# A change to a kernel

A Trainium2 kernel in raw Bass. Each change is traced through the code before it is run; then its result is given, and at the end why.

## The inputs

From the reference program:

~~~python
kernel_name = 'mk_conv_attn_hybrid_d2_conv_nhwc256_8cb289'
~~~

The reference program's inputs, by name, type and shape:

~~~text
x: float32 [8, 32, 32, 256]
L0_conv_conv_w: float32 [3, 3, 256, 192]
L0_conv_conv_b: float32 [192]
L0_conv_qkv_w: float32 [256, 192]
L0_conv_qkv_b: float32 [192]
L0_conv_attn_w: float32 [64, 64]
L0_conv_attn_b: float32 [64]
L0_conv_key_rel_w: float32 [63, 8]
L0_conv_key_rel_h: float32 [63, 8]
L1_attn_W_q: float32 [256, 128]
L1_attn_W_k: float32 [256, 128]
L1_attn_W_v: float32 [256, 128]
L1_attn_W_o: float32 [128, 256]
L1_attn_b_o: float32 [256]
L1_ffn_Wr: float32 [256, 8]
L1_ffn_br: float32 [8]
L1_ffn_W1: float32 [8, 256, 512]
L1_ffn_b1: float32 [8, 512]
L1_ffn_W2: float32 [8, 512, 256]
L1_ffn_b2: float32 [8, 256]
L1_ffn_gamma: float32 [256]
L1_ffn_beta: float32 [256]
~~~

## The kernel

This version passes the check below. Parts that the changes do not touch are left out, as marked.

~~~python
import concourse.bass as bass
from concourse import mybir
from contextlib import ExitStack
f32 = mybir.dt.float32
f32r = mybir.dt.float32r
ALU = mybir.AluOpType
ACT = mybir.ActivationFunctionType
AX = mybir.AxisListType
P = 128
B, H, W, C = 8, 32, 32, 256
TOK = H * W
TT = TOK // P
KC = C // P
NH, DH = 8, 8
DK = NH * DH
CONV_OUT = C - DK
TAPS = 9
HP, WP = H + 2, W + 2
HALF = TOK // 2
GROUPS = 2
HG = NH // GROUPS
REL = 2 * W - 1
GN_SIZE = 8
U = 128
E, F, TOPK = 8, 512, 2
FC = F // P
FIRST = B // 2
def bits(ap):
    return ap.bitcast(f32)
def make_identity(nc, pool, ident, made):
    nc.gpsimd.memset(ident, 0.0)
    pool.drain()
    nc.gpsimd.affine_select(out=ident, in_=ident, compare_op=ALU.not_equal, fill=1.0, base=0,
                            pattern=[[-1, P]], channel_multiplier=1).then_inc(made, 1)
def newton(nc, dve, rstd, var, tmp):
    nc.vector.tensor_tensor(tmp, rstd, rstd, ALU.mult)
    dve.drain()
    nc.vector.tensor_tensor(tmp, tmp, var, ALU.mult)
    dve.drain()
    nc.vector.tensor_scalar(tmp, tmp, -0.5, 1.5, ALU.mult, ALU.add)
# ... lines 41 to 47 stand in the diff
        ident = sb("c_ident", [P, P])
        gavg = sb("c_gavg", [P, P])
        fold = sb("c_fold", [P, DK])
        w_st = bits(hl[:]).rearrange("p a b n -> p (a b n)")[:, 0:KC * TAPS * CONV_OUT].rearrange(
            "p (k t o) -> p k t o", k=KC, t=TAPS)
# ... lines 53 to 71 left out
        st6 = sb("c_st6", [P, KC, 2, 6])
# ... lines 73 to 78 left out
        rstd = sb("c_rstd", [P, KC])
        tmp = sb("c_tmp", [P, KC])
# ... lines 81 to 84 left out
        vT = sb("c_vT", [P, TOK])
        va = sb("c_va", [P, TT, NH, 32])
        acc = [ctx.enter_context(nc.psum_tensor(f"c_acc{i}", [P, HALF], f32)) for i in range(4)]
        wide = [ctx.enter_context(nc.psum_tensor(f"c_wide{i}", [P, TOK], f32)) for i in range(2)]
        w_loaded, w_split, consts = sem("c_w_loaded"), sem("c_w_split"), sem("c_consts")
        w0_high, w0_split = [sem(f"c_w0_high{k}") for k in range(KC)], sem("c_w0_split")
        kr_loaded, rows_loaded, masks = sem("c_kr_loaded"), sem("c_rows_loaded"), sem("c_masks")
        x_loaded, x_turned, xT_ready = sem("c_x_loaded"), sem("c_x_turned"), sem("c_xT_ready")
# ... lines 93 to 102 left out
        UNITS = [("kq", 0), ("conv0", 0), ("kq", 1), ("conv0", 1), ("v", 0), ("conv1", 0), ("v", 1), ("conv1", 1)]
# ... lines 104 to 108 left out
        before = lambda b: FIRST * len(UNITS) + (b - FIRST) * len(UNITS_REL) if later(b) else b * len(UNITS)
# ... lines 110 to 128 left out
        with nc.Block() as block:
# ... lines 130 to 384 left out
            def _(pe):
                def turn(p, first=False):
# ... lines 387 to 437 left out
                def image(b, s, prefetch):
# ... lines 439 to 450 left out
                    for t in range(TT):
                        m = nc.tensor.matmul(wide[1][:, t * DK:(t + 1) * DK], vT[:, t * P:(t + 1) * P], fold[:],
                                             start=True, stop=True)
                    m.then_inc(va_turned, 1)
                for free in unit_read:
                    pe.sem_inc(free, 1)
                pe.sem_inc(va_turned, 1)
                pe.wait_ge(consts, 2)
                turn(0, first=True)
# ... lines 460 to 466 stand in the diff
    ROW_Q = 2 * W + H
    ROW_M = ROW_Q + 3 * DH
    with ExitStack() as ctx:
        sb = lambda name, shape, dt=f32: ctx.enter_context(nc.sbuf_tensor(name, shape, dt))
        sem = lambda name: ctx.enter_context(nc.semaphore(name))
        ident = sb("a_ident", [P, P])
        ones_hot = sb("a_ones_hot", [P, HALF])
        qf = [sb(f"a_qf{i}", [P, HG, 2, TOK], f32r) for i in range(BUFS - 1)]
        qf.append(q_all[:].rearrange("p (h a) n -> p h a n", a=2))
        kf = [sb(f"a_kf{i}", [P, HG, TOK], f32r) for i in range(BUFS - 1)]
# ... lines 477 to 482 left out
        max_loaded = [sem(f"a_max_loaded{h}") for h in range(HG)]
# ... lines 484 to 486 left out
        out_ready, out_stored = sem("a_out_s"), sem("a_out_stored")
# ... lines 488 to 503 left out
        def all_groups(eng, period):
            steps = (NG - 3) // BUFS
# ... lines 506 to 542 left out
        def first_pass_maxima(dve, n, whole, only=None):
# ... lines 544 to 562 left out
        def first_pass(pe, n, j, whole, s, half, va_after=0):
# ... lines 564 to 574 left out
        LAST = B - FIRST
        RELS = [(wh, g) for g in range(GROUPS) for wh in range(2)]
# ... lines 577 to 584 left out
        rel_stored = [sem(f"a_rel_stored{r}") for r in range(len(RELS))]
# ... lines 586 to 589 left out
        with (nc.sbuf_tensor("a_hl", [P, 2, LAST, TOK], f32r) as own_hl, nc.psum_tensor("a_rel0", [P, 4, LAST, W], f32) as r0,
              nc.psum_tensor("a_rel1", [P, 4, LAST, W], f32) as r1, nc.psum_tensor("a_rel2", [P, 4, LAST, W], f32) as r2,
              nc.psum_tensor("a_rel3", [P, 4, LAST, W], f32) as r3, nc.Block() as block):
# ... lines 593 to 595 left out
            def _(sp):
                load_queries(sp, 0, 0)
                sp.wait_ge(built[0], 1)
                load_keys(sp, 0, 0)
                sp.wait_ge(first_stored, 32 * len(RELS))
                load_queries(sp, 1, 1)
                sp.wait_ge(built[1], 1)
                load_keys(sp, 1, 1)
                for r, (wh, g) in enumerate(RELS):
                    sp.wait_ge(rel_lo, RU * (r + 1))
                    for part in range(2):
                        sp.dma_start(rel_d[FIRST:B, g, wh, part].rearrange("b p n -> p b n"), bits(hl[r % 2][:, part])).then_inc(rel_stored[r], 16)
                maxima(sp, 0, 0, True)
                for stored in rel_stored:
                    sp.wait_ge(stored, 32)
            @block.gpsimd
            def _(pool):
                nc.gpsimd.memset(ones_hot[:], 0.0)
                pool.drain()
                xs, ys = [[0, H // 2], [-1, W]], [[-1, H // 2], [0, W]]
                for base, pattern in ((ROW_W[0], xs), (ROW_W[1], xs), (ROW_H[0], ys), (ROW_H[1], ys), (ROW_M, [[0, HALF]])):
                    nc.gpsimd.affine_select(out=ones_hot[:], in_=ones_hot[:], compare_op=ALU.not_equal, fill=1.0, base=-base,
                                            pattern=pattern, channel_multiplier=1)
                    pool.drain()
                nc.gpsimd.sem_inc(made, 1)
                make_identity(nc, pool, ident[:], made)
            @block.scalar
            def _(act):
                for r, (wh, g) in enumerate(RELS):
                    if r == 1:
                        act.wait_ge(made, 1)
                        for h in range(HG):
                            last = nc.scalar.activation(kf[1][:, h].rearrange("p (a n) -> p a n", a=2), both_halves, ACT.Copy)
                        last.then_inc(built[1], 1)
                        act.wait_ge(first_stored, 32 * len(RELS))
                    elif r:
                        act.wait_ge(rel_stored[r - 2], 32)
                    for n in range(RU):
                        act.wait_ge(rel_done, r * RU + n + 1)
                        nc.scalar.activation(rel_target(hl[r % 2][:, 0], wh, n), rel_ps[n % BANKS][:], ACT.Copy).then_inc(rel_hi, 1)
            @block.vector
            def _(dve):
                dve.wait_ge(made, 1)
                for h in range(HG):
                    last = nc.vector.tensor_copy(kf[0][:, h].rearrange("p (a n) -> p a n", a=2), both_halves)
                last.then_inc(built[0], 1)
                for what, i, n in order:
                    if what == "rel":
                        dve.wait_ge(rel_hi, i * RU + n + 1)
                        wh = RELS[i][0]
                        nc.vector.tensor_tensor(rel_target(hl[i % 2][:, 1], wh, n), rel_ps[n % BANKS][:],
                                                rel_target(bits(hl[i % 2][:, 0]), wh, n), ALU.subtract).then_inc(rel_lo, 1)
                    elif what == "logits":
                        logits_max(dve, 0, n, 0, n)
                    else:
                        first_pass_maxima(dve, 0, True, i)
            @block.tensor
            def _(pe):
                for what, i, n in order:
                    if what == "rel":
# ... lines 656 to 658 left out
                        for j in range(4):
                            c = 4 * n + j
                            q = q_all[:, FIRST:B, c::W] if wh == 0 else q_all[:, FIRST:B, c * W:(c + 1) * W]
                            for k, bdp in enumerate((bd_hi, bd_lo)):
                                m = nc.tensor.matmul(rel_ps[n % BANKS][:, j], bdp[:, wh, g, HG * (W - 1 - c):HG * (2 * W - 1 - c)], q,
# ... lines 664 to 667 left out
                        pe.wait_ge(made, 2)
                        pe.wait_ge(loaded[0], 16 * (LOADS - 1))
                    for half in range(2):
                        if what == "logits":
                            logits(pe, 0, 0, n, 0, n, half)
# ... lines 673 to 678 stand in the diff
        st = [ctx.enter_context(nc.psum_tensor(f"a_st{i}", [P, HALF], f32)) for i in range(2)]
        pv = ctx.enter_context(nc.psum_tensor("a_pv", [P, TOK], f32))
        with nc.Block() as block:
            @block.sync
            def _(sp):
# ... lines 684 to 691 left out
                def load_v(n, j):
                    sp.dma_start(va[j][:].rearrange("p t h c -> p (t h c)"), va_d.rearrange("b g p c -> (b g) p c")[n]).then_inc(loaded[j], 16)
# ... lines 694 to 700 left out
                def store(n):
                    sp.wait_ge(out_ready, n * 2 + 4)
                    sp.dma_start(att_d.rearrange("b g p n -> (b g) p n")[n], out[:]).then_inc(out_stored, 16)
                sp.sem_inc(out_stored, 16)
                for n in range(BUFS - 1):
                    load_v(n, n)
                sp.dma_start(bits(kf[BUFS - 1][:]).rearrange("p h (a n) -> p (h a) n", a=2),
                             ones_hot[:].rearrange("p (a n) -> p a n", a=1).to_broadcast([P, 2 * HG, HALF])).then_inc(built[BUFS - 1], 16)
# ... lines 709 to 714 stand in the diff
                    cols = slice(half * HALF, (half + 1) * HALF)
                    act.wait_ge(pv_done, n * 2 * TT + 2 * TT + 3 + half)
                    if half == 0:
                        act.wait_ge(out_stored, n * 16 + 16)
                    nc.scalar.activation(out[:, cols], pv[:, cols], ACT.Copy).then_inc(out_ready, 1)
                def period(n, j, more, ahead):
                    for u in range(NS):
                        t, h, half = u // (2 * HG), u // 2 % HG, u % 2
                        act.wait_ge(st_done, n * NS + u + 1)
                        if h == half == 0:
                            act.wait_ge(pv_done, n * 2 * TT + 2 * t + 2)
                        nc.scalar.activation(probs[:, t % 2, h, half * HALF:(half + 1) * HALF], st[half][:], ACT.Exp
                                             ).then_inc(exp_done, 1)
                        if u in (3, 7) and not (isinstance(n, int) and n == 0):
                            copy_out(n - 1, u // 4)
                all_groups(act, period)
                for half in range(2):
                    copy_out(NG - 1, half)
            @block.vector
            def _(dve):
                def period(n, j, more, ahead):
                    if more:
                        first_pass_maxima(dve, n + 1, ahead)
                all_groups(dve, period)
            @block.tensor
            def _(pe):
# ... lines 741 to 748 left out
                def weighted(n, j, t, half):
# ... lines 750 to 753 left out
                    if t == 0:
                        pe.wait_ge(out_ready, n * 2 + half + 1)
# ... lines 756 to 773 left out
                                for half in range(2):
                                    first_pass(pe, n + 1, (j + 1) % BUFS, ahead, step, half)
                pe.sem_inc(exp_done, 2)
                pe.sem_inc(pv_done, 4)
                pe.sem_inc(out_ready, 2)
# ... lines 779 to 785 stand in the diff
        sem = lambda name: ctx.enter_context(nc.semaphore(name))
        QT = TT // 2
        ident = sb("b_ident", [P, P])
        wp = sb("b_wp", [P, GROUPS, DK])
        pb = sb("b_pb", [P, 1])
        w_st = sb("b_w_st", [P, KC, 3, U])
        w_hi, w_lo = sb("b_w_hi", [P, KC, 3, U], f32r), sb("b_w_lo", [P, KC, 3, U], f32r)
        wo = sb("b_wo", [P, C])
        bo = sb("b_bo", [P, C])
# ... lines 795 to 799 left out
        st6, mv = sb("b_st6", [P, QT, 6]), sb("b_mv", [P, QT, 2])
        var, rstd, tmp, shift = (sb(f"b_{n}", [P, 2, QT]) for n in ("var", "rstd", "tmp", "shift"))
# ... lines 802 to 813 left out
        t_sb = [sb(f"b_t{j}", [P, QT, C]) for j in range(2)]
# ... lines 815 to 821 left out
        consts, proj_loaded, w_loaded, w_split = sem("b_consts"), sem("b_proj_loaded"), sem("b_w_loaded"), sem("b_w_split")
# ... lines 823 to 829 left out
        var_ready, rstd_ready, shift_ready, u_ready, res_ready = (sem(f"b_{n}_s") for n in ("var", "rstd", "shift", "u", "res"))
# ... lines 831 to 876 left out
        half = lambda j: slice(j * HALF, (j + 1) * HALF)
# ... lines 878 to 880 left out
        by_tile = lambda ap: ap.rearrange("p (t c) -> p t c", t=2)
        by_chunk = lambda ap: ap.rearrange("p (c n) -> p c n", c=KC)
        with nc.Block() as block:
# ... lines 884 to 979 left out
            def _(pool):
                nc.gpsimd.memset(wp[:], 0.0).then_inc(consts, 1)
                make_identity(nc, pool, ident[:], consts)
                def run(steps):
                    for what, k, n, s in steps:
                        if what == "proj":
                            pool.wait_ge(att_loaded[k], n * (16 * (1 + GROUPS)) + 16 * (1 + GROUPS))
                            nc.gpsimd.tensor_tensor(att[k][:], att[k][:], rsb[k][:], ALU.mult).then_inc(norm_ready, 1)
                        if what == "apply":
                            x1 = xb[s][:, k * QT:(k + 1) * QT, :]
                            pool.wait_ge(u_ready, n * 2 + k + 1)
                            nc.gpsimd.tensor_tensor(x1, x1, u[:], ALU.add)
                            pool.drain()
                            pool.wait_ge(w_loaded, 16 * 5)
                            nc.gpsimd.tensor_tensor(x1, x1, bo_all, ALU.add).then_inc(res_ready, 1)
                bo_all = bo[:].rearrange("p (a c) -> p a c", a=1).to_broadcast([P, QT, C])
                all_images(pool, run)
# ... lines 997 to 1141 left out
            def _(pe):
                def run(steps):
                    for what, k, n, s in steps:
# ... lines 1145 to 1215 left out
                        elif what == "turn":
                            pe.wait_ge(v_ready, n * 2 + k // 2 + 1)
                            pe.wait_ge(c_read, n * NCS + c_at("turn", k) + 1)
                            for t in range(2):
                                for c in range(KC):
                                    m = nc.tensor.transpose(by_chunk(c_ps[:])[:, c, tile(t)], v2[:, (2 * k + t) % QT, tile(c)], ident[:])
                            m.then_inc(c_done, 1)
                pe.sem_inc(exp_done, 1)
                pe.sem_inc(pT_ready, 1)
                pe.sem_inc(o_read, 1)
                pe.sem_inc(a_read, 1)
                pe.sem_inc(b_read, 1)
                pe.sem_inc(c_read, 1)
# ... lines 1229 to 1235 stand in the diff
        sem = lambda name: ctx.enter_context(nc.semaphore(name))
        parts = sb("r2_parts", [P, B, KC, TT // 2])
        vm = sb("r2_vm", [P, KC, B])
        wr = sb("r2_wr", [P, KC, E])
        br = sb("r2_br", [B, E])
        ones = sb("r2_ones", [B, B])
        lg, rw, scale = sb("r2_lg", [B, E]), sb("r2_rw", [B, E]), sb("r2_scale", [B, E])
        nmax, total = sb("r2_nmax", [B, 1]), sb("r2_total", [B, 1])
        best, idx = sb("r2_best", [B, 8]), sb("r2_idx", [B, 8], mybir.dt.uint32)
        wts = sb("r2_wts", [B, TOPK])
# ... lines 1246 to 1250 left out
        with nc.Block() as block:
            @block.sync
            def _(sp):
                sp.dma_start(parts[:].rearrange("p b c f -> p b (c f)"), vsum_d.rearrange("b p c f -> p b (c f)")).then_inc(loaded, 16)
                sp.dma_start(wr[:], w_r.rearrange("(c p) e -> p c e", p=P)).then_inc(loaded, 16)
                sp.dma_start(br[:], b_r.rearrange("(a e) -> a e", a=1).to_broadcast([B, E])).then_inc(loaded, 16)
                sp.wait_ge(chosen, 1)
                sp.dma_start(wts_d, wts[:]).then_inc(stored, 16)
                sp.dma_start(idx_d, idx[:, 0:TOPK]).then_inc(stored, 16)
                sp.wait_ge(stored, 32)
            @block.scalar
            def _(act):
                for i, (out, in_) in enumerate(((rw, lg), (rw, lg), (wts, best[:, 0:TOPK]))):
                    act.wait_ge(max_ready, i + 1)
                    nc.scalar.activation(out[:], in_ if i == 2 else in_[:], ACT.Exp, bias=nmax[:], accum_out=total[:]
                                         ).then_inc(exp_ready, 1)
            @block.vector
            def _(dve):
# ... lines 1269 to 1295 left out
                softmax(wts[:], best[:, 0:TOPK], 2).then_inc(chosen, 1)
            @block.tensor
            def _(pe):
                pe.wait_ge(vm_ready, 1)
                for c in range(KC):
                    m = nc.tensor.matmul(logits[:], vm[:, c, :], wr[:, c, :], start=c == 0, stop=c == KC - 1)
                m.then_inc(logits_done, 1)
# ... lines 1303 to 1309 stand in the diff
        sem = lambda name: ctx.enter_context(nc.semaphore(name))
# ... lines 1311 to 1326 stand in the diff
        b2w = [sb(f"x_b2w{s}", [P, KC]) for s in range(2)]
        vT = [sb(f"x_vT{s}", [P, KC, TOK]) for s in range(2)]
# ... lines 1329 to 1351 stand in the diff
                steps.append(("hidden", k, b, s))
                if k >= LATE:
                    steps.append(("expert", k - LATE, b, s))
                elif before:
                    steps.append(("expert", UNITS - LATE + k, b - 1, 1 - s))
# ... lines 1357 to 1385 stand in the diff
                out_v = out.rearrange("b h w c -> b (h w) c").rearrange("b (t p) c -> b p t c", p=P)
                t_v = t_d.rearrange("b (t p) c -> b p t c", p=P)
                def load_tokens(n, s, first=False):
                    if not first:
                        sp.wait_ge(z_ready, n * 2)
                        sp.nop(nofuse=True)
                    sp.dma_start(vT[s][:], vT_d[n].rearrange("c p n -> p c n")).then_inc(v_loaded, 16)
                    sp.dma_start(wts[s][:], wts_d[n].rearrange("(a k) -> a k", a=1).to_broadcast([P, TOPK])).then_inc(small_loaded, 16)
                def load_experts(n, s, first=False):
                    sp.dma_start(idx[:], idx_d[n].rearrange("(a k) -> a k", a=1)).then_inc(idx_loaded, 16)
                    if first:
                        load_tokens(n, s, first)
                    sp.wait_ge(idx_loaded, n * 16 + 16)
# ... lines 1399 to 1411 stand in the diff
                        for k, e in enumerate(chosen):
                            sp.dma_start(b1_sb[s][:, k], b1[e].rearrange("(c p) -> p c", p=P)).then_inc(small_loaded, 16)
                            sp.dma_start(b2_sb[s][:, k], b2[e].rearrange("(c p) -> p c", p=P)).then_inc(small_loaded, 16)
                def load_t(n, j, first=False):
                    if not first:
                        sp.wait_ge(out_stored, n * 32 + j * 16)
                        sp.nop(nofuse=True)
                    sp.dma_start(t_sb[:], t_v[n, :, j * HT:(j + 1) * HT, :]).then_inc(t_loaded, 16)
                def store(n, j):
                    sp.wait_ge(out_ready, n * 2 + j + 2)
                    sp.nop(nofuse=True)
                    sp.dma_start(out_v[n, :, j * HT:(j + 1) * HT, :], t_sb[:]).then_inc(out_stored, 16)
# ... lines 1424 to 1432 left out
                load_t(0, 0, first=True)
                sp.dma_start(gam[:], gamma.rearrange("(a c) -> a c", a=1).to_broadcast([P, C])).then_inc(rows_loaded, 16)
                sp.dma_start(bet[:], beta.rearrange("(a c) -> a c", a=1).to_broadcast([P, C])).then_inc(rows_loaded, 16)
                image(0, 0, False, True)
                with sp.Fori(1, B - 2, 2) as b:
                    image(b, 1, True, True)
                    image(b + 1, 0, True, True)
                image(B - 1, 1, True, False)
                store(B - 1, 1)
# ... lines 1442 to 1463 stand in the diff
            def _(act):
                def run(steps):
                    for what, k, n, s in steps:
                        if what == "split":
# ... lines 1468 to 1540 stand in the diff
                def run(steps):
                    for what, k, n, s in steps:
# ... lines 1543 to 1588 stand in the diff
def build(nc, a, out):
    def scratch(name, shape, dt=f32):
        return nc.dram_tensor(name, shape, dt, kind="Internal").ap()
    mixT_d = scratch("mixT_d", (B, KC, P, TOK))
    kq_d = scratch("kq_d", (B, GROUPS, 2, 2, HG * DH, TOK))
    rel_d = scratch("rel_d", (B, GROUPS, 2, 2, P, TOK))
    va_d = scratch("va_d", (B, GROUPS, P, TT * HG * 32))
    att_d = scratch("att_d", (B, GROUPS, P, TOK))
    rsum_d = scratch("rsum_d", (B, GROUPS, HG, TOK))
    t_d = scratch("t_d", (B, TOK, C))
    vT_d = scratch("vT_d", (B, KC, P, TOK))
    vsum_d = scratch("vsum_d", (B, P, KC, TT // 2))
    wts_d, idx_d = scratch("wts_d", (B, TOPK)), scratch("idx_d", (B, TOPK), mybir.dt.uint32)
    with (nc.sbuf_tensor("shared", [P, 2, FIRST, TOK], f32r) as shared,
          nc.sbuf_tensor("q_all", [P, B, TOK], f32r) as q_all,
          nc.sbuf_tensor("bd_hi", [P, 2, GROUPS, REL * HG], f32r) as bd_hi,
          nc.sbuf_tensor("bd_lo", [P, 2, GROUPS, REL * HG], f32r) as bd_lo,
          nc.semaphore("rel_first_stored") as first_stored):
# ... lines 1607 to 1627 left out
~~~

## The check

Each version is built for the chip and then run in the instruction-level simulator with its race detector on. The run must end, and the outputs must be finite and agree with the reference within bounds. A version can fail by a data race, a semaphore race, a deadlock, NaN or inf, wrong values, a read of memory that it has not written, or a refusal by the build. The simulator fills memory that was never written with NaN and refuses most reads of bytes that still belong to an earlier tile. The race detector takes semaphore waits and drains, with what follows from them, as order. Queue order serves between TensorE's matmuls and transposes, except in the row-tile case below; on another engine it does not order a compute instruction's write after an earlier compute instruction's read, whatever the distance. It also counts as data races, when nothing orders them, two engines on one PSUM bank and 32-partition quadrant, reads included; two matmuls from different row tiles of one tiling mode into one bank and quadrant; and two Pool instructions in which different Q7 cores both read or both write the same 16 partitions, the cores being counted from each operand's start partition. A wait on an engine's compute instruction covers its earlier compute instructions. Most reads of SBUF or PSUM bytes last written under another tensor's name are refused, padding included.

## Change 1, to the kernel above

~~~diff
--- before.py
+++ after.py
@@ -41,7 +41,7 @@
     dve.drain()
     nc.vector.tensor_tensor(rstd, rstd, tmp, ALU.mult)
     dve.drain()
-def conv_phase(nc, x, conv_w, conv_b, qkv_w, qkv_b, rel_w, rel_h, q_all, bd_hi, bd_lo, hl, rel_stored, mixT_d, kq_d, rel_d, va_d):
+def convolutions(nc, x, conv_w, conv_b, qkv_w, qkv_b, rel_w, rel_h, q_all, bd_hi, bd_lo, hl, rel_stored, mixT_d, kq_d, rel_d, va_d):
     with ExitStack() as ctx:
         sb = lambda name, shape, dt=f32: ctx.enter_context(nc.sbuf_tensor(name, shape, dt))
         sem = lambda name: ctx.enter_context(nc.semaphore(name))
@@ -460,7 +460,7 @@
                 group_mean(0)
                 group_dev(0)
                 all_images(pe, image)
-def attention_phase(nc, q_all, bd_hi, bd_lo, shared, first_stored, kq_d, rel_d, va_d, att_d):
+def attention(nc, q_all, bd_hi, bd_lo, shared, first_stored, kq_d, rel_d, va_d, att_d, w1, w2, w_d):
     NG = B * GROUPS
     BUFS = 3
     ROW_W, ROW_H = (0, W), (2 * W, 2 * W + H // 2)
@@ -673,6 +673,9 @@
                         else:
                             first_pass(pe, 0, 0, True, i, half, va_after=16)
         kf.append(sb(f"a_kf{BUFS - 1}", [P, HG, TOK], f32r))
+        w_st = sb("a_w_st", [P, F])
+        w_hi, w_lo = bd_hi[:].rearrange("p w g n -> p (w g n)")[:, 0:F], bd_lo[:].rearrange("p w g n -> p (w g n)")[:, 0:F]
+        w_loaded, w_split, w_stored = sem("a_w_loaded"), sem("a_w_split"), sem("a_w_stored")
         va = [sb(f"a_va{i}", [P, TT, HG, 32]) for i in range(BUFS)]
         probs = bits(shared[:])
         out = sb("a_out", [P, TOK])
@@ -709,6 +712,29 @@
                 all_groups(sp, period)
                 store(NG - 1)
                 sp.wait_ge(out_stored, 16 * (NG + 1))
+            @block.gpsimd
+            def _(pool):
+                w1_v = w1.rearrange("e (c p) f -> e c p f", p=P)
+                w2_v = w2.rearrange("e (h c p) d -> e h p c d", h=2, p=P)
+                for e in range(E):
+                    for i in range(4):
+                        n = 4 * e + i
+                        if n:
+                            pool.wait_ge(w_split, n)
+                        if i < 2:
+                            pool.dma_start(w_st[:], w1_v[e, i]).then_inc(w_loaded, 16)
+                        else:
+                            pool.dma_start(w_st[:].rearrange("p (c d) -> p c d", c=2), w2_v[e, i - 2]).then_inc(w_loaded, 16)
+                        pool.wait_ge(w_loaded, 16 * (n + 1))
+                        if n:
+                            pool.wait_ge(w_stored, 32 * n)
+                        nc.gpsimd.tensor_copy(w_hi, w_st[:])
+                        pool.drain()
+                        nc.gpsimd.tensor_tensor(w_lo, w_st[:], bits(w_hi), ALU.subtract).then_inc(w_split, 1)
+                        pool.wait_ge(w_split, n + 1)
+                        for part, buf in enumerate((w_hi, w_lo)):
+                            pool.dma_start(w_d[e, :, i, part], bits(buf)).then_inc(w_stored, 16)
+                pool.wait_ge(w_stored, 32 * 4 * E)
             @block.scalar
             def _(act):
                 def copy_out(n, half):
@@ -779,7 +805,7 @@
                 all_groups(pe, period)
                 for half in range(2):
                     weighted(NG - 1, (NG - 1) % BUFS, TT - 1, half)
-def self_attention_phase(nc, x, attn_w, attn_b, w_q, w_k, w_v, w_o, b_o, mixT_d, att_d, rsum_d, t_d, vT_d, vsum_d):
+def self_attention(nc, x, attn_w, attn_b, w_q, w_k, w_v, w_o, b_o, mixT_d, att_d, rsum_d, t_d, vT_d, vsum_d):
     with ExitStack() as ctx:
         sb = lambda name, shape, dt=f32: ctx.enter_context(nc.sbuf_tensor(name, shape, dt))
         ps = lambda name, n: ctx.enter_context(nc.psum_tensor(name, [P, n], f32))
@@ -1229,7 +1255,7 @@
                 pe.wait_ge(consts, 2)
                 pe.wait_ge(proj_loaded, 16 * (NH + 1))
                 all_images(pe, run)
-def router_phase(nc, w_r, b_r, vsum_d, wts_d, idx_d):
+def router(nc, w_r, b_r, vsum_d, wts_d, idx_d):
     CAPACITY = float(-(-B * TOK * 5 // (4 * E)))
     with ExitStack() as ctx:
         sb = lambda name, shape, dt=f32: ctx.enter_context(nc.sbuf_tensor(name, shape, dt))
@@ -1303,7 +1329,7 @@
                 pe.wait_ge(made, 1)
                 pe.wait_ge(rw_ready, 1)
                 nc.tensor.matmul(loads[:], ones[:], rw[:], start=True, stop=True).then_inc(loads_done, 1)
-def expert_phase(nc, w1, b1, w2, b2, gamma, beta, t_d, vT_d, wts_d, idx_d, out):
+def experts(nc, b1, b2, gamma, beta, t_d, vT_d, wts_d, idx_d, w_d, out):
     with ExitStack() as ctx:
         sb = lambda name, shape, dt=f32: ctx.enter_context(nc.sbuf_tensor(name, shape, dt))
         ps = lambda name, n: ctx.enter_context(nc.psum_tensor(name, [P, n], f32))
@@ -1311,16 +1337,13 @@
         HT = TT // 2
         UNITS = 2 * TOPK * FC
         LATE = 3
-        NW = 2 * TOPK
         HB = 4
+        GB = 4
         ident = sb("x_ident", [P, P])
         gam, bet = sb("x_gam", [P, C]), sb("x_bet", [P, C])
+        power = sb("x_power", [P, HT])
         idx = sb("x_idx", [1, TOPK], mybir.dt.uint32)
-        w1_st, w2_st = sb("x_w1_st", [P, TOPK, KC, F]), sb("x_w2_st", [P, TOPK, FC, C])
-        w1_hi = [sb(f"x_w1_hi{s}", [P, TOPK, KC, F], f32r) for s in range(2)]
-        w1_lo = [sb(f"x_w1_lo{s}", [P, TOPK, KC, F], f32r) for s in range(2)]
-        w2_hi = [sb(f"x_w2_hi{s}", [P, TOPK, FC, C], f32r) for s in range(2)]
-        w2_lo = [sb(f"x_w2_lo{s}", [P, TOPK, FC, C], f32r) for s in range(2)]
+        w = [sb(f"x_w{s}", [P, TOPK, 4, 2, F], f32r) for s in range(2)]
         b1_sb = [sb(f"x_b1{s}", [P, TOPK, FC]) for s in range(2)]
         b2_sb = [sb(f"x_b2{s}", [P, TOPK, KC]) for s in range(2)]
         wts = [sb(f"x_wts{s}", [P, TOPK]) for s in range(2)]
@@ -1329,23 +1352,24 @@
         v_hi = [sb(f"x_v_hi{s}", [P, KC, TOK], f32r) for s in range(2)]
         v_lo = [sb(f"x_v_lo{s}", [P, KC, TOK], f32r) for s in range(2)]
         t_sb = sb("x_t", [P, HT, C])
-        hid = [sb(f"x_hid{i}", [P, HALF]) for i in range(2)]
+        hid = [sb(f"x_hid{i}", [P, HALF]) for i in range(GB)]
         h_hi = [sb(f"x_h_hi{i}", [P, HALF], f32r) for i in range(HB)]
         h_lo = [sb(f"x_h_lo{i}", [P, HALF], f32r) for i in range(HB)]
         z = sb("x_z", [P, KC, HALF])
         zt = sb("x_zt", [P, HT, C])
         st6, mv = sb("x_st6", [P, HT, 6]), sb("x_mv", [P, HT, 2])
-        var, rstd, tmp = sb("x_var", [P, HT]), sb("x_rstd", [P, HT]), sb("x_tmp", [P, HT])
+        var, rstd, shift = sb("x_var", [P, HT]), sb("x_rstd", [P, HT]), sb("x_shift", [P, HT])
         h_ps = [ps(f"x_h_ps{i}", HALF) for i in range(2)]
         y_ps = [[ps(f"x_y_ps{j}{c}", HALF) for c in range(KC)] for j in range(2)]
         z_ps = [ps(f"x_z_ps{i}", 2 * C) for i in range(2)]
         consts, idx_loaded, small_loaded, v_loaded = (sem(f"x_{n}") for n in ("consts", "idx_l", "small_l", "v_l"))
-        w_loaded = [sem(f"x_w_loaded{i}") for i in range(NW)]
+        w_loaded = [[sem(f"x_w_loaded{s}{i}") for i in range(2 * TOPK)] for s in range(2)]
         rows_loaded, t_loaded = sem("x_rows_l"), sem("x_t_l")
-        whi_ready, w_split, vhi_ready, v_split = sem("x_whi_s"), sem("x_w_split"), sem("x_vhi_s"), sem("x_v_split")
-        h_done, hid_ready, h_split, y_done = sem("x_h_done"), sem("x_hid_s"), sem("x_h_split"), sem("x_y_done")
-        z_ready, turned, zt_ready = sem("x_z_s"), sem("x_turned"), sem("x_zt_s")
-        var_ready, rstd_ready, normed_ready, out_ready, out_stored = (sem(f"x_{n}") for n in ("var_s", "rstd_s", "normed_s", "out_s", "out_stored"))
+        vhi_ready, v_split = sem("x_vhi_s"), sem("x_v_split")
+        h_done, hid_ready, hhi_ready, h_split, y_done = (sem(f"x_{n}") for n in ("h_done", "hid_s", "hhi_s", "h_split", "y_done"))
+        z_ready, turned, power_ready = sem("x_z_s"), sem("x_turned"), sem("x_power_s")
+        var_ready, rstd_ready, shift_ready, normed_ready, out_ready, out_stored = (
+            sem(f"x_{n}") for n in ("var_s", "rstd_s", "shift_s", "normed_s", "out_s", "out_stored"))
         def period(b, s, before, after):
             steps = []
             for k in range(UNITS):
@@ -1357,29 +1381,26 @@
                 j = k // (UNITS // 2)
                 if before or j:
                     n, q = (b, s) if j else (b - 1, 1 - s)
-                    what = {LATE - 1: "sum", LATE + 1: "turn", LATE + 2: "stats", LATE + 3: "rsqrt", LATE + 4: "norm"}.get(k % (UNITS // 2))
+                    what = {LATE - 1: "sum", LATE: "turn", LATE + 1: "stats", LATE + 2: "shift", LATE + 3: "norm", LATE + 4: "final"}.get(k % (UNITS // 2))
                     if what:
                         steps.append((what, 1 - j, n, q))
-                if k == UNITS - 4 and after:
-                    steps.append(("split", 0, b + 1, 1 - s))
-                if 0 <= k - UNITS // 2 < NW and after:
-                    steps.append(("weights", k - UNITS // 2, b + 1, 1 - s))
+                if k >= UNITS - 4 and k < UNITS - 4 + KC and after:
+                    steps.append(("split", k - UNITS + 4, b + 1, 1 - s))
             return steps
         def all_images(eng, run):
-            run([("split", 0, 0, 0)] + [("weights", i, 0, 0) for i in range(NW)])
+            run([("split", c, 0, 0) for c in range(KC)])
             run(period(0, 0, False, True))
             with eng.Fori(1, B - 1, 2) as b:
                 run(period(b, 1, True, True))
                 run(period(b + 1, 0, True, True))
             run(period(B - 1, 1, True, False))
             run([("expert", UNITS - LATE + k, B - 1, 1) for k in range(LATE)])
-            run([(what, 1, B - 1, 1) for what in ("sum", "turn", "stats", "rsqrt", "norm")])
+            run([(what, 1, B - 1, 1) for what in ("sum", "turn", "stats", "shift", "norm", "final")])
         half = lambda j: slice(j * HALF, (j + 1) * HALF)
         tile = lambda t: slice(t * P, (t + 1) * P)
-        def weight(i, s):
-            k, second = i // 2, i % 2
-            return [w[:, k] for w in ((w2_st, w2_hi[s], w2_lo[s]) if second else (w1_st, w1_hi[s], w1_lo[s]))]
         unit = lambda k: (k // (UNITS // 2), k // FC % TOPK, k % FC)
+        by_tile = lambda i: z_ps[i // 2][:, i % 2 * C:(i % 2 + 1) * C]
+        SMALL = 16 * (2 * TOPK + 1)
         with nc.Block() as block:
             @block.sync
             def _(sp):
@@ -1399,13 +1420,14 @@
                     sp.nop(nofuse=True)
                     chosen = [sp.value_load(idx[0:1, k:k + 1], min_val=0, max_val=E - 1) for k in range(TOPK)]
                     if not first:
-                        sp.wait_ge(w_split, n * NW)
+                        sp.wait_ge(y_done, n * UNITS - UNITS + HB)
                         sp.nop(nofuse=True)
                     for k, e in enumerate(chosen):
-                        sp.dma_start(w1_st[:, k], w1[e].rearrange("(c p) f -> p c f", p=P)).then_inc(w_loaded[2 * k], 16)
-                        sp.dma_start(w2_st[:, k], w2[e].rearrange("(c p) d -> p c d", p=P)).then_inc(w_loaded[2 * k + 1], 16)
+                        for second in range(2):
+                            sp.dma_start(bits(w[s][:, k, 2 * second:2 * second + 2]), w_d[e, :, 2 * second:2 * second + 2]
+                                         ).then_inc(w_loaded[s][2 * k + second], 16)
                     if not first:
-                        sp.wait_ge(small_loaded, n * (16 * (2 * TOPK + 1)))
+                        sp.wait_ge(small_loaded, n * SMALL)
                         sp.nop(nofuse=True)
                         load_tokens(n, s)
                     with nc.allow_non_contiguous_dma(reason="biases of an expert, a word per partition"):
@@ -1442,22 +1464,12 @@
                 sp.wait_ge(out_stored, 32 * B)
             @block.gpsimd
             def _(pool):
-                wide = lambda row: row[:].rearrange("p (a c) -> p a c", a=1).to_broadcast([P, HT, C])
                 def run(steps):
                     for what, k, n, s in steps:
-                        if what == "weights":
-                            pool.wait_ge(whi_ready, n * NW + k + 1)
-                            st, hi, lo = weight(k, s)
-                            nc.gpsimd.tensor_tensor(lo, st, bits(hi), ALU.subtract).then_inc(w_split, 1)
-                        if what == "norm":
-                            pool.wait_ge(rows_loaded, 32)
-                            pool.wait_ge(normed_ready, n * 2 + k + 1)
-                            nc.gpsimd.tensor_tensor(zt[:], zt[:], wide(gam), ALU.mult)
-                            pool.drain()
-                            nc.gpsimd.tensor_tensor(zt[:], zt[:], wide(bet), ALU.add)
-                            pool.drain()
-                            pool.wait_ge(t_loaded, n * 32 + k * 16 + 16)
-                            nc.gpsimd.tensor_tensor(t_sb[:], t_sb[:], zt[:], ALU.add).then_inc(out_ready, 1)
+                        if what == "shift":
+                            pool.wait_ge(var_ready, n * 2 + k + 1)
+                            nc.gpsimd.tensor_tensor(rstd[:], var[:], power[:], ALU.pow).then_inc(rstd_ready, 1)
+                nc.gpsimd.memset(power[:], -0.5)
                 make_identity(nc, pool, ident[:], consts)
                 all_images(pool, run)
             @block.scalar
@@ -1468,73 +1480,71 @@
                             act.wait_ge(v_loaded, n * 16 + 16)
                             if not (isinstance(n, int) and n == 0):
                                 act.wait_ge(y_done, n * UNITS - UNITS + HB)
-                            nc.scalar.activation(v_hi[s][:], vT[s][:], ACT.Copy).then_inc(vhi_ready, 1)
-                        if what == "weights":
-                            act.wait_ge(w_loaded[k], n * 16 + 16)
-                            st, hi, lo = weight(k, s)
-                            nc.scalar.activation(hi, st, ACT.Copy).then_inc(whi_ready, 1)
+                            nc.scalar.activation(v_hi[s][:, k], vT[s][:, k], ACT.Copy).then_inc(vhi_ready, 1)
                         if what == "hidden":
                             j, e, f = unit(k)
                             act.wait_ge(h_done, n * UNITS + k + 1)
                             act.wait_ge(h_split, n * UNITS + k + 1)
                             if k == 0:
-                                act.wait_ge(small_loaded, n * (16 * (2 * TOPK + 1)) + 16 * (2 * TOPK + 1))
-                            nc.scalar.activation(hid[k % 2][:], h_ps[k % 2][:], ACT.Gelu, bias=b1_sb[s][:, e, f:f + 1]
+                                act.wait_ge(small_loaded, n * SMALL + SMALL)
+                            nc.scalar.activation(hid[k % GB][:], h_ps[k % 2][:], ACT.Gelu, bias=b1_sb[s][:, e, f:f + 1]
                                                  ).then_inc(hid_ready, 1)
-                        if what == "turn":
-                            for i in range(2):
-                                act.wait_ge(turned, n * 4 + k * 2 + i + 1)
-                                if i == 0:
-                                    act.wait_ge(out_ready, n * 2 + k + 1)
-                                nc.scalar.activation(zt[:, 2 * i:2 * i + 2, :], z_ps[i][:].rearrange("p (t c) -> p t c", t=2),
-                                                     ACT.Copy).then_inc(zt_ready, 1)
-                        if what == "rsqrt":
-                            nc.scalar.preload_act_table_set("natural_log_exp_and_others")
-                            act.wait_ge(var_ready, n * 2 + k + 1)
-                            nc.scalar.activation(rstd[:], var[:], ACT.Ln)
                             act.drain()
-                            nc.scalar.activation(rstd[:], rstd[:], ACT.Exp, scale=-0.5).then_inc(rstd_ready, 1)
+                            act.wait_ge(y_done, n * UNITS + k + 1)
+                            nc.scalar.activation(h_hi[k % HB][:], hid[k % GB][:], ACT.Copy, scale=wts[s][:, e:e + 1]).then_inc(hhi_ready, 1)
+                        if what == "norm":
+                            act.wait_ge(shift_ready, n * 2 + k + 1)
+                            act.wait_ge(out_ready, n * 2 + k + 1)
+                            for i in range(HT):
+                                last = nc.scalar.activation(zt[:, i, :], by_tile(i), ACT.Identity, bias=shift[:, i:i + 1], scale=rstd[:, i:i + 1])
+                            last.then_inc(normed_ready, 1)
                 all_images(act, run)
             @block.vector
             def _(dve):
+                row = lambda r: r[:].rearrange("p (a c) -> p a c", a=1).to_broadcast([P, HT, C])
                 def run(steps):
                     for what, k, n, s in steps:
                         if what == "split":
-                            dve.wait_ge(vhi_ready, n + 1)
-                            nc.vector.tensor_tensor(v_lo[s][:], vT[s][:], bits(v_hi[s][:]), ALU.subtract).then_inc(v_split, 1)
-                            dve.wait_ge(small_loaded, n * (16 * (2 * TOPK + 1)) + 16 * (2 * TOPK + 1))
-                            nc.vector.tensor_scalar(b2w[s][:], b2_sb[s][:, 0], wts[s][:, 0:1], None, ALU.mult)
-                            dve.drain()
-                            nc.vector.scalar_tensor_tensor(b2w[s][:], b2_sb[s][:, 1], wts[s][:, 1:2], b2w[s][:], ALU.mult, ALU.add)
+                            dve.wait_ge(vhi_ready, n * KC + k + 1)
+                            nc.vector.tensor_tensor(v_lo[s][:, k], vT[s][:, k], bits(v_hi[s][:, k]), ALU.subtract).then_inc(v_split, 1)
+                            if k == 0:
+                                dve.wait_ge(small_loaded, n * SMALL + SMALL)
+                                nc.vector.tensor_scalar(b2w[s][:], b2_sb[s][:, 0], wts[s][:, 0:1], None, ALU.mult)
+                                dve.drain()
+                                nc.vector.scalar_tensor_tensor(b2w[s][:], b2_sb[s][:, 1], wts[s][:, 1:2], b2w[s][:], ALU.mult, ALU.add)
                         if what == "hidden":
                             j, e, f = unit(k)
-                            dve.wait_ge(hid_ready, n * UNITS + k + 3)
-                            dve.wait_ge(y_done, n * UNITS + k + 1)
-                            nc.vector.tensor_scalar(h_hi[k % HB][:], hid[k % 2][:], wts[s][:, e:e + 1], None, ALU.mult)
-                            dve.drain()
-                            nc.vector.scalar_tensor_tensor(h_lo[k % HB][:], hid[k % 2][:], wts[s][:, e:e + 1], bits(h_hi[k % HB][:]),
+                            dve.wait_ge(hhi_ready, n * UNITS + k + 1)
+                            nc.vector.scalar_tensor_tensor(h_lo[k % HB][:], hid[k % GB][:], wts[s][:, e:e + 1], bits(h_hi[k % HB][:]),
                                                            ALU.mult, ALU.subtract).then_inc(h_split, 1)
                         if what == "sum":
                             dve.wait_ge(y_done, n * UNITS + (k + 1) * (UNITS // 2) + HB)
+                            dve.wait_ge(turned, n * 2 + k)
                             for c in range(KC):
                                 last = nc.vector.scalar_tensor_tensor(z[:, c, :], y_ps[k][c][:], b2w[s][:, c:c + 1], vT[s][:, c, half(k)],
                                                                       ALU.add, ALU.add)
                             last.then_inc(z_ready, 1)
                         if what == "stats":
-                            dve.wait_ge(zt_ready, n * 4 + k * 2 + 4)
+                            dve.wait_ge(turned, n * 2 + k + 1)
                             for i in range(HT):
-                                nc.vector.bn_stats(st6[:, i, :], zt[:, i, :])
+                                nc.vector.bn_stats(st6[:, i, :], by_tile(i))
                             dve.drain()
                             for i in range(HT):
                                 nc.vector.bn_aggr(mv[:, i, :], st6[:, i, :])
                             dve.drain()
                             nc.vector.tensor_scalar(var[:], mv[:, :, 1], 1e-5, None, ALU.add).then_inc(var_ready, 1)
+                        if what == "shift":
+                            dve.wait_ge(rstd_ready, n * 2 + k + 1)
+                            nc.vector.scalar_tensor_tensor(shift[:], mv[:, :, 0], -1.0, rstd[:], ALU.mult, ALU.mult).then_inc(shift_ready, 1)
                         if what == "norm":
-                            dve.wait_ge(rstd_ready, n * 2 + k + 1)
-                            newton(nc, dve, rstd[:], var[:], tmp[:])
-                            for i in range(HT):
-                                last = nc.vector.tensor_scalar(zt[:, i, :], zt[:, i, :], mv[:, i, 0:1], rstd[:, i:i + 1], ALU.subtract, ALU.mult)
-                            last.then_inc(normed_ready, 1)
+                            dve.wait_ge(rows_loaded, 32)
+                            dve.wait_ge(t_loaded, n * 32 + k * 16 + 16)
+                            nc.vector.tensor_tensor(t_sb[:], t_sb[:], row(bet), ALU.add)
+                        if what == "final":
+                            dve.wait_ge(normed_ready, n * 2 + k + 1)
+                            nc.vector.tensor_tensor(zt[:], zt[:], row(gam), ALU.mult)
+                            dve.drain()
+                            nc.vector.tensor_tensor(t_sb[:], t_sb[:], zt[:], ALU.add).then_inc(out_ready, 1)
                 all_images(dve, run)
             @block.tensor
             def _(pe):
@@ -1543,46 +1553,68 @@
                         if what == "hidden":
                             j, e, f = unit(k)
                             if k == 0:
-                                pe.wait_ge(v_split, n + 1)
+                                pe.wait_ge(v_split, n * KC + KC)
                             if j == f == 0:
-                                pe.wait_ge(w_split, n * NW + 2 * e + 1)
+                                pe.wait_ge(w_loaded[s][2 * e], (n - s) * 8 + 16)
                             pe.wait_ge(hid_ready, n * UNITS + k + 1)
                             i = 0
                             for c in range(KC):
-                                for w, v in ((w1_hi, v_hi), (w1_hi, v_lo), (w1_lo, v_hi)):
-                                    m = nc.tensor.matmul(h_ps[k % 2][:], w[s][:, e, c, tile(f)], v[s][:, c, half(j)],
+                                for part, v in ((0, v_hi), (0, v_lo), (1, v_hi)):
+                                    m = nc.tensor.matmul(h_ps[k % 2][:], w[s][:, e, c, part, tile(f)], v[s][:, c, half(j)],
                                                          start=i == 0, stop=i == 3 * KC - 1)
                                     i += 1
                             m.then_inc(h_done, 1)
                         if what == "expert":
                             j, e, f = unit(k)
-                            pe.wait_ge(h_split, n * UNITS + k + 3)
+                            pe.wait_ge(h_split, n * UNITS + k + 1 + GB)
                             if j == f == 0:
-                                pe.wait_ge(w_split, n * NW + 2 * e + 2)
+                                pe.wait_ge(w_loaded[s][2 * e + 1], (n - s) * 8 + 16)
                             if k % (UNITS // 2) == 0:
                                 pe.wait_ge(z_ready, n * 2 + j + 1)
                             first, last = e + f == 0, e == TOPK - 1 and f == FC - 1
                             for c in range(KC):
-                                for i, (w, h) in enumerate(((w2_hi, h_hi), (w2_hi, h_lo), (w2_lo, h_hi))):
-                                    m = nc.tensor.matmul(y_ps[j][c][:], w[s][:, e, f, tile(c)], h[k % HB][:],
-                                                         start=first and i == 0, stop=last and i == 2)
+                                for i, (part, h) in enumerate(((0, h_hi), (0, h_lo), (1, h_hi))):
+                                    m = nc.tensor.matmul(y_ps[j][c][:], w[s][:, e, 2 + f // 2, part, f % 2 * C + c * P:f % 2 * C + (c + 1) * P],
+                                                         h[k % HB][:], start=first and i == 0, stop=last and i == 2)
                             m.then_inc(y_done, 1)
                         if what == "turn":
                             pe.wait_ge(z_ready, n * 2 + k + 3)
-                            for i in range(2):
-                                pe.wait_ge(zt_ready, n * 4 + k * 2 + i + 1)
-                                for t in range(2):
-                                    for c in range(KC):
-                                        m = nc.tensor.transpose(z_ps[i][:, t * C + c * P:t * C + (c + 1) * P], z[:, c, tile(2 * i + t)], ident[:])
-                                m.then_inc(turned, 1)
+                            pe.wait_ge(normed_ready, n * 2 + k)
+                            for i in range(HT):
+                                for c in range(KC):
+                                    m = nc.tensor.transpose(by_tile(i)[:, tile(c)], z[:, c, tile(i)], ident[:])
+                            m.then_inc(turned, 1)
                 pe.sem_inc(hid_ready, 2)
-                pe.sem_inc(h_split, 2)
+                pe.sem_inc(h_split, GB)
                 pe.sem_inc(y_done, HB)
                 pe.sem_inc(z_ready, 2)
-                pe.sem_inc(zt_ready, 2)
                 pe.sem_inc(out_ready, 1)
                 pe.wait_ge(consts, 1)
                 all_images(pe, run)
+_operands = {}
+def conv_phase(nc, *operands):
+    _operands["conv"] = operands
+def attention_phase(nc, *operands):
+    _operands["attention"] = operands
+def self_attention_phase(nc, *operands):
+    _operands["self_attention"] = operands
+def router_phase(nc, *operands):
+    _operands["router"] = operands
+def expert_phase(nc, w1, b1, w2, b2, gamma, beta, t_d, vT_d, wts_d, idx_d, out):
+    x, conv_w, conv_b, qkv_w, qkv_b, rel_w, rel_h = _operands["conv"][:7]
+    mixT_d, kq_d, rel_d, va_d = _operands["conv"][12:]
+    att_d = _operands["attention"][8]
+    w_d = nc.dram_tensor("w_d", (E, P, 4, 2, F), f32, kind="Internal").ap()
+    with (nc.sbuf_tensor("p_shared", [P, 2, FIRST, TOK], f32r) as shared,
+          nc.sbuf_tensor("p_q_all", [P, B, TOK], f32r) as q_all,
+          nc.sbuf_tensor("p_bd_hi", [P, 2, GROUPS, REL * HG], f32r) as bd_hi,
+          nc.sbuf_tensor("p_bd_lo", [P, 2, GROUPS, REL * HG], f32r) as bd_lo,
+          nc.semaphore("p_first_stored") as first_stored):
+        convolutions(nc, x, conv_w, conv_b, qkv_w, qkv_b, rel_w, rel_h, q_all, bd_hi, bd_lo, shared, first_stored, mixT_d, kq_d, rel_d, va_d)
+        attention(nc, q_all, bd_hi, bd_lo, shared, first_stored, kq_d, rel_d, va_d, att_d, w1, w2, w_d)
+    self_attention(nc, *_operands["self_attention"])
+    router(nc, *_operands["router"])
+    experts(nc, b1, b2, gamma, beta, t_d, vT_d, wts_d, idx_d, w_d, out)
 _INS = ["x"] + ["L0_conv_" + n for n in ("conv_w", "conv_b", "qkv_w", "qkv_b", "attn_w", "attn_b", "key_rel_w", "key_rel_h")] + \
     ["L1_attn_" + n for n in ("W_q", "W_k", "W_v", "W_o", "b_o")] + \
     ["L1_ffn_" + n for n in ("Wr", "br", "W1", "b1", "W2", "b2", "gamma", "beta")]
~~~

### Trace

1. The hunks in order.
- `conv_phase`, `attention_phase`, `self_attention_phase`, `router_phase` and `expert_phase` bodies are renamed. `attention` gains `w1, w2, w_d`.
- Attention's second block gains `a_w_st` [128,512], views of `bd_hi`/`bd_lo` as `w_hi`/`w_lo`, three semaphores and a Pool program.
- `experts` drops the staging and hi/lo weight tiles for `w[s]` [P,2,4,2,512]. It also gains `power`, `shift`, four `hid` buffers, per-slot `w_loaded`, and `hhi_ready`, `shift_ready`, `power_ready`.
- The schedule becomes sum, turn, stats, shift, norm, final at k%8 = 2..7, with split in two pieces at k = 12, 13.
- SP loads pre-split weights behind `y_done`. Pool computes `pow`, ACT writes `h_hi` and normalises, and DVE applies gamma, beta and the residual.
- PE indexes `w` by part. The phase wrappers only record operands, and `expert_phase` runs everything.

2. Wrapper operands. Conv's list after `nc` is seven inputs, then `q_all, bd_hi, bd_lo, hl, rel_stored` at 7..11, so `[12:]` is `mixT_d, kq_d, rel_d, va_d`. Attention's index 8 is `att_d`. The new SBUF tensors are `p_shared` and so on. Is the outer `shared` group still open? The calls are left out. The old expert tiles held 80 KiB of weights and well over 60 KiB more beside them, which would not fit with 72 KiB of shared tensors, so that phase was already outside.

3. Attention space, bytes per partition. `shared` 32768, `q_all` 32768, bd pair 8064, ident 512, `ones_hot` 2048, two `qf` 65536, three `kf` 49152, three `va` 12288, `out` 4096, `w_st` 2048: sum 209280. The Trainium skill's SBUF page gives about 208 KiB usable, so about 3500 bytes remain for tiles in the left-out lines 477 to 482. Those tiles cannot be counted; the printed sum fits.

4. Pool loop, n = 0. The DMA fills `w_st`, `w_loaded` ≥ 16, copy to `w_hi`, drain, subtract to `w_lo`, `w_split` = 1 and waited, then two stores raise `w_stored` to 32. n = 1: `w_split` ≥ 1 frees `w_st`; `w_stored` ≥ 32 frees `w_hi`/`w_lo`. n = 31 needs 992; the end waits 1024, exactly 64 stores of 16. Only full totals are waited for, so the DMA page's warning about partial counts is respected. `bd_hi` holds 1008 words, and 512 are used. Its printed readers are in the earlier Block. Whether lines 741 to 773 touch it is not shown; the printed calls use `qf`, `kf` and `va`.

5. Layout. `w2_v[e,h]` puts row (2h+c)·128+p at column c·256+d. PE reads part 2+f//2 at `f % 2 * C + c * P`, which is the same place. `w1_v[e,c]` is part c, columns `tile(f)`. Each SP load moves [128,2,2,512] on both sides.

6. Weight slots. `y_done` starts at 4. Before loading image n, SP waits 16n-12, i.e. all experts of image n-2, the last user of `w[s]`. Counts: slot 0, n=2: 2·8+16 = 32, second load. Slot 1, n=1: 16; n=3: 32. Could this new SP wait deadlock? `load_tokens` just after waits `z_ready` ≥ 2n, meaning sum (n-2,1), which itself follows those experts. The old wait was at least as late.

7. Hidden chain, K = 16n+k. Gelu waits `h_split` ≥ K+1 with 4 preset: unit K-4 is split, so `hid[k%4]` is free of DVE and, through `hhi_ready`, of ACT's own read. A drain orders Gelu before the scaled Copy. That Copy waits `y_done` ≥ K+1, unit K-4 done, freeing `h_hi` and, transitively, `h_lo`. PE expert K waits `h_split` ≥ K+5. PE issues hidden K then expert K-3, and Copy K needs expert K-4 only, so no cycle arises. `h_ps` still waits for Gelu K-2.

8. Removed drain in DVE hidden: does it uncover `b2w`? For image 0 the second `b2w` write precedes sum (0,0). That sum waits `y_done` ≥ 12, unit 7, whose PE work waited on DVE's `h_split` for unit 7, later than `b2w`. A wait on that instruction covers earlier ones. For later images the stats or final drains also intervene.

9. Epilogue, m = 2n+k. Sum waits `turned` ≥ m, so `z` is free. Turn waits `z_ready` ≥ m+3 (preset 2) and `normed_ready` ≥ m, so ACT has finished `z_ps` of m-1. Stats waits `turned` ≥ m+1; ACT norm comes after `shift_ready`. PE, DVE and ACT thus never meet on a `z_ps` bank. m=0 waits for zero norms; m=15 for 15.

10. Small tiles. Pool overwrites `rstd` after `var_ready` m+1, which follows turn m, which followed norm m-1; DVE's shift m-1 is earlier on DVE. `shift` is covered by the same chain. `mv` is rewritten after the drain behind `bn_stats`. `var` is rewritten after `rstd_ready` m. `power` is read after `make_identity`'s drain.

11. `t_sb`. DVE norm adds beta after `t_loaded`; final multiplies `zt`, drains, then adds, so the beta sum is visible. `zt` is rewritten only when `out_ready` ≥ m+1 (preset 1), final m-1. Store waits m+2. Could DVE's new `t_loaded` wait stall? For (b,0) at k=14 it needs store (b-1,1), whose final is at k=7. For (b-1,1) at k=6 it needs a final at k=15 one period back. The SP image order is left out, but its waits are on earlier steps.

12. Splits. `v_split` 2n+2 covers both chunks; `vhi_ready` 2n+k+1 matches ACT's order. `wts[s]`, now read by ACT too, is reloaded after sum (n-2,1), which follows every `h_split` of that image. `SMALL` = 80 is five DMAs.

13. Operand rules. `bn_stats` reads 256 fp32 PSUM columns. Identity takes [P,1] bias and scale; Copy takes a [P,1] scale, a pointer scale being an allowed ACTIVATE operand. Pool `pow` reads and writes SBUF only; the Trainium skill does not say whether Pool takes `pow` there. Mathematically (-mean)·rstd plus rstd·x is right, and var+1e-5 is positive. PSUM stays at 2+4+2 banks. Expert SBUF shrinks.

14. Weighing. No printed line yields a race, cycle or wrong index. The remaining risks are build ones: the about 3500 bytes of step 3 and Pool `pow`. The riskiest changed access is ACT's `zt` write from `z_ps`, closed by `act.wait_ge(out_ready, n * 2 + k + 1)` with PE's `normed_ready` wait. The forecast is a pass.

Verdict before the run: it passes the check (chance of passing: 80 in 100).

### Result

The version passed the check. It also gave the right result on a Trainium2 chip.

## Why change 1 passed

A near version failed with a data race:

~~~text
RaceCondition: Single-core race (core 0)
WRITE(x_hid0) without proper synchronization with prior op READ(x_hid0) which is DVE instruction #1690, but this WRITE is only synchronized with DVE instructions through #1687.
[cut]
~~~

From that version to this one (the hunks that bear on the fault; 4 others are left out):

~~~diff
--- before.py
+++ after.py
@@ -1339,5 +1339,5 @@
         LATE = 3
         HB = 4
-        GB = 3
+        GB = 4
         ident = sb("x_ident", [P, P])
         gam, bet = sb("x_gam", [P, C]), sb("x_bet", [P, C])
@@ -1567,7 +1567,7 @@
                         if what == "expert":
                             j, e, f = unit(k)
-                            pe.wait_ge(h_split, n * UNITS + k + 4)
+                            pe.wait_ge(h_split, n * UNITS + k + 1 + GB)
                             if j == f == 0:
-                                pe.wait_ge(w_loaded[2 * e + 1], n * 16 + 16)
+                                pe.wait_ge(w_loaded[s][2 * e + 1], (n - s) * 8 + 16)
                             if k % (UNITS // 2) == 0:
                                 pe.wait_ge(z_ready, n * 2 + j + 1)
~~~

The easiest place to break was the hand-over between images of the `hid` ring. ACT writes `hid[k % GB]`, and `k` restarts at 0 for each image, while the semaphore counts run on as K = 16n+k.

With `GB = 4`, 16 is a multiple of 4, so the previous user of a buffer is always K-4. `act.wait_ge(h_split, n * UNITS + k + 1)`, over the preset `pe.sem_inc(h_split, GB)`, means that DVE has finished units through K-4. That is exactly enough.

With `GB = 3` the same wait covers units through K-3. Inside an image that fits, but k=15 and the next k=0 both use buffer 0. For n=1, k=0 the wait is 17, less 3 preset: 14 splits, through unit 13. Unit 15 may still be reading. Buffers 1 and 2 hand over safely (units 13 and 14, covered through 14 and 15).

The message names `x_hid0` alone, with a DVE read later than the last one synchronised. The pair is likely this one, since the ids are not mapped to units. The rule comes from the code's own arithmetic and the message. The per-slot `w_loaded` is a separate edit, and this message shows nothing about it.

The trace in hindsight. The forecast was right. Step 7 decided it: its counts for `hid`, `h_hi` and `h_ps` recount correctly. It took K-4 as the last user of `hid[k%4]` without checking that 16 divides by 4, the one fact that fails at `GB = 3`. Step 14 named `zt` as the riskiest access instead.

Step 6 ends loosely. "The old wait was at least as late" holds for the `z_ready` wait in `load_tokens`, which was there before. It does not hold for the `w_split` wait that the change replaced: that one was met at k = 11 of image n-2's period, while the new `y_done` wait is met only at k = 2 of the next.

Step 3 rested on left-out tiles: about 3500 bytes remained for them, and the build now shows that they fit. Step 13's doubt over Pool `pow` is settled by the build and the chip run. Step 4's doubt about `bd_hi` readers and step 11's image order also rested on left-out lines; the simulator reported nothing there.

To carry over. When a change gives a ring of buffers a new size and indexes it by a counter that restarts each outer iteration, check that the size divides the iteration's unit count, or recount the wait across the restart.
